# A change to a kernel

A Trainium2 kernel in raw Bass. Each change is traced through the code before it is run; then its result is given, and at the end why.

## The inputs

The reference program's inputs, by name, type and shape:

~~~text
x: float32 [4, 256, 256]
ctx_1024: float32 [4, 4096, 256]
mask_BxS2_bk0: bool [4, 4096]
L0_xattn_g1: float32 [256]
L0_xattn_b1: float32 [256]
L0_xattn_g2: float32 [256]
L0_xattn_b2: float32 [256]
L0_xattn_Wq: float32 [256, 1024]
L0_xattn_Wkv: float32 [256, 2048]
L0_xattn_Wout: float32 [1024, 256]
L0_attn_Wq: float32 [256, 256]
L0_attn_bq: float32 [256]
L0_attn_Wk: float32 [2, 256, 256]
L0_attn_bk: float32 [2, 256]
L0_attn_Wv: float32 [2, 256, 256]
L0_attn_bv: float32 [2, 256]
L0_attn_Wo: float32 [256, 256]
L0_attn_bo: float32 [256]
L0_attn_ln_g: float32 [256]
L0_attn_ln_b: float32 [256]
L0_ffn_Wqkv: float32 [6, 256, 3072]
L0_ffn_q_scale: float32 [6, 64]
L0_ffn_k_scale: float32 [6, 64]
L0_ffn_Wo: float32 [6, 1024, 256]
L0_ffn_ln_g: float32 [6, 256]
L0_ffn_ln_b: float32 [6, 256]
L0_ffn_W1: float32 [6, 256, 1364]
L0_ffn_b1: float32 [6, 1364]
L0_ffn_W2: float32 [6, 682, 256]
L0_ffn_b2: float32 [6, 256]
~~~

## The kernel

This version passes the check below. Parts that the changes do not touch are left out, as marked.

~~~python
from contextlib import ExitStack
import concourse.bass as bass
import numpy as np
from concourse import mybir
F32 = mybir.dt.float32
F32R = mybir.dt.float32r
I32 = mybir.dt.int32
U8 = mybir.dt.uint8
ALU = mybir.AluOpType
ACT = mybir.ActivationFunctionType
AX = mybir.AxisListType
P = 128
B, T, D = 4, 256, 256
S = 4096
H, DH = 16, 64
INNER = H * DH
PAIRS = H // 2
TT = T // P
KD = D // P
CHUNK = 256
# ... lines 21 to 23 left out
LAYERS = 6
FF = int(D * 4 * 2 / 3)
FM = (FF + P - 1) // P
FWIDE = [FF // FM + (m < FF % FM) for m in range(FM)]
FAT = [sum(FWIDE[:m]) for m in range(FM)]
WINDOW = 64
LH, LD = 16, 16
EPS = 1e-5
HIGH, LOW = 0, 1
PARTS = ((HIGH, HIGH), (LOW, HIGH), (HIGH, LOW))
FAR = 3.0e38
# ... lines 35 to 44 left out
R_G1, R_B1, R_G2, R_B2, R_BQ, R_LG, R_LB = (2 * j for j in range(7))
# ... lines 46 to 64 left out
    scale = base[None, :] ** ((t - T // 2) / np.float32(WINDOW // 2))[:, None]
    scale = np.concatenate([scale, scale], -1).astype(np.float32)
    sign = np.where(np.arange(DH) < DH // 2, -1.0, 1.0).astype(np.float32)
    both = [(np.cos(freqs) * s, np.sin(freqs) * sign * s) for s in (-np.float32(QK_SCALE) * scale, 1.0 / scale)]
# ... lines 69 to 73 left out
class Chain:
    def __init__(self, eng, sem, base=0):
        self.eng, self.sem, self.base, self.n = eng, sem, base, 0
    def link(self, ins):
        self.n += 1
        ins.then_inc(self.sem, 1)
        self.eng.wait_ge(self.sem, self.base + self.n)
def hold(eng, sem):
    eng.sem_inc(sem, 1)
def begin_at(eng, count, sems):
    for sem in sems:
# ... lines 85 to 92 left out
        self.cols = self.sb("cols", [P, ROWS])
        self.ident = self.const[:, C_ID:C_ID + P]
# ... lines 95 to 147 left out
        src = io["ffn_b2"].rearrange("(o i) d -> o i d", o=1).broadcast_to([P, LAYERS, D])
        eng.dma_start(self.b2[:, :, :], src).then_inc(self.b2_in, 16)
    def sb(self, name, shape, dt=F32, ctx=None, side=None):
        return (ctx or self.ctx).enter_context(self.nc.sbuf_tensor(name, shape, dt, side=side))
    def banks(self, name, ctx):
        return ctx.enter_context(self.nc.psum_tensor(name, [P, 8, 512], F32))
    def sem(self, name):
        return self.ctx.enter_context(self.nc.semaphore(name))
def cross_attention(k):
    nc, io = k.nc, k.io
    k.place_linear_weights()
    U = 16
    with ExitStack() as ctx:
        sb = lambda name, shape, dt=F32: k.sb(name, shape, dt, ctx)
# ... lines 162 to 164 left out
        wkv = sb("wkv", [P, 2, KD, 2 * INNER], F32R)
# ... lines 166 to 171 left out
        lats = k.y
        lat = sb("lat", [P, TT, D])
        ctx_raw = sb("ctx_raw", [P, KT, D])
        chunk_mask = sb("chunk_mask", [P, CHUNK], U8)
        bias = sb("bias", [P, CHUNK])
        no_bias = sb("no_bias", [P, CHUNK])
        xn = sb("xn", [P, KT, D])
# ... lines 179 to 184 stand in the diff
        prob = sb("prob", [P, TT, H, CHUNK])
# ... lines 186 to 191 stand in the diff
        rstd = sb("rstd", [P, B * TT])
        half = sb("half", [P, B * TT])
        top = sb("top", [P, TT, H])
# ... lines 195 to 199 left out
        total = sb("total", [P, TT, H])
        rtotal = sb("rtotal", [P, TT, H])
        ps = k.banks("ps_cross", ctx)
        PROJ, SCORE, TURN, OUT = 0, 2, 4, 6
        BACK = (PROJ, OUT)
        sem = k.sem
        const_in, x_in, mask_in, w_in = sem("const_in"), sem("x_in"), sem("mask_in"), sem("w_in")
        rows_zero, rows_in, cols_full = sem("rows_zero"), sem("rows_in"), sem("cols_full")
        words_out, words_in, wkv_loaded, w_high, w_split = (
# ... lines 209 to 214 stand in the diff
        p_ready, o_scaled, total_done = sem("p_ready"), sem("o_scaled"), sem("total_done")
        pT_full, pT_done, o_full, oT_done = sem("pT_full"), sem("pT_done"), sem("o_full"), sem("oT_done")
        back_full, back_done = sem("back_full"), sem("back_done")
        fin_ready, fin_full, fin_done = sem("fin_ready"), sem("fin_full"), sem("fin_done")
        x_full, x_done = sem("x_full"), sem("x_done")
        dve_step, pool_step, sp_held, dve_held, pool_held, lats_done = (
            sem(f"cross_{n}") for n in ("dve_step", "pool_step", "sp_held", "dve_held", "pool_held", "lats_done"))
        ctx_dram = io["ctx_1024"].rearrange("b (c t p) d -> (b c) p t d", p=P, t=KT)
        mask_dram = io["mask"].rearrange("b (c n) -> (b c) n", n=CHUNK)
        def attended(eng, b):
            return eng.value_load(word[0:1, bass.ds(b, 1)], min_val=0, max_val=2 ** CHUNKS - 1)
        def chunks(eng, bits, body):
            with eng.Fori(0, CHUNKS // GROUP) as g:
                with eng.If((bits >> (g * GROUP)) & (2 ** GROUP - 1)):
                    with eng.Fori(0, GROUP) as n:
                        c = eng.snap(g * GROUP + n)
                        with eng.If((bits >> c) & 1):
                            body(c)
        block = ctx.enter_context(nc.Block())
        @block.sync
        def _(sp):
# ... lines 236 to 262 left out
            with sp.Fori(1, B + 1) as turn:
                b = turn - 1
                def load(c):
# ... lines 266 to 269 left out
                    sp.wait_ge(bias_done, uc)
# ... lines 271 to 276 left out
        def _(pe):
            u_reg, uc_reg = pe.alloc_register("pe_u"), pe.alloc_register("pe_uc")
# ... lines 279 to 282 left out
            pe.transpose(ps[:, OUT, 0:ROWS], rows[0:ROWS, :], k.ident[0:ROWS, 0:ROWS]).then_inc(cols_full, 1)
            def turn_input(src):
                for kk in range(KD):
# ... lines 286 to 293 stand in the diff
                    for i in range(2):
# ... lines 295 to 309 stand in the diff
                        pair = 2 * j + i
# ... lines 311 to 319 stand in the diff
                pe.wait_ge(s_read, u + 2 * pair)
                for t in range(TT):
                    for i in range(2):
                        head = slice(i * DH, (i + 1) * DH)
# ... lines 324 to 340 stand in the diff
            def turn_probs(u, pair):
                pe.wait_ge(p_ready, u + 2 * pair + 2)
                for t in range(KT):
                    s = 2 * pair + t
                    pe.wait_ge(pT_done, u + (s - 1 if s >= 2 else 0))
                    for i in range(2):
                        for lt in range(TT):
# ... lines 348 to 357 stand in the diff
                    for i in range(2):
                        ins = pe.matmul(ps[i * DH:(i + 1) * DH, OUT + pair % 2, 0:T],
                                        v[:, t, (2 * pair + i) * DH:(2 * pair + i + 1) * DH],
                                        probT[:, pair % 2, t, i * T:(i + 1) * T], start=t == 0, stop=t == KT - 1)
                ins.then_inc(o_full, 2)
            def back(u, part):
                pe.wait_ge(oT_done, u + 8 * (part + 1))
                for t in range(TT):
                    for i in range(4):
                        ins = pe.transpose(ps[:, BACK[part] + t, i * P:(i + 1) * P],
                                           oT[:, 4 * part + i, t * P:(t + 1) * P], k.ident)
                    ins.then_inc(back_full, 4)
            def turn_next(u, more):
                with pe.If(more):
                    uc = pe.snap(uc_reg)
                    pe.wait_ge(xn_ready, uc + U)
# ... lines 374 to 454 stand in the diff
            act.wait_ge(wkv_loaded, 16)
            for part in range(2):
                for kk in range(KD):
# ... lines 458 to 470 stand in the diff
                act.wait_ge(o_scaled, u)
                act.wait_ge(total_done, u)
                act.wait_ge(top_done, u + 8 * (part + 1))
                heads = slice(8 * part, 8 * part + 8)
                act.activation(alpha[:, :, heads], drop[:, :, heads], ACT.Exp).then_inc(alpha_done, U // 2)
            def exps(u, pair):
                for h in (2 * pair, 2 * pair + 1):
                    for t in range(TT):
                        ins = act.activation(prob[:, t, h, :], prob[:, t, h, :], ACT.Exp, bias=new_top[:, t, h:h + 1],
                                             scale=-1.0, accum_out=chunk_sum[:, t, h:h + 1])
                ins.then_inc(p_ready, 2)
            def output_out(u, pair):
                if pair == 0:
# ... lines 484 to 531 stand in the diff
            for r, first in ((u_reg, U), (uc_reg, U), (ln_reg, 4)):
                dve.reg_mov(r, first)
            chain = Chain(dve, dve_step)
            chain.link(dve.memset(no_bias[:, :], 0.0))
            def norm(ch, src, dst, ln, tiles):
# ... lines 537 to 543 left out
                dve.tensor_scalar(var[:, 0:len(tiles)], mv[:, 0:len(tiles), 1], EPS, None, ALU.add).then_inc(ln_var, 1)
# ... lines 545 to 556 left out
            chain.link(dve.tensor_reduce(chunk_any[:, :], mask_rows[:, :].rearrange("b (c n) -> b c n", n=CHUNK), AX.X, ALU.max))
            chain.link(dve.tensor_tensor(chunk_any[:, :], chunk_any[:, :], k.const[0:B, C_BIT:C_BIT + CHUNKS], ALU.mult))
            chain.link(dve.tensor_reduce(word_f[:, :], chunk_any[:, :], AX.X, ALU.add))
# ... lines 560 to 577 stand in the diff
                    dve.wait_ge(k_full, u + 4 * (j + 1))
                    dve.tensor_copy(kT[:, 2 * j:2 * j + 2, :], ps[:, PROJ + j % 2, :].rearrange("p (i n) -> p i n", i=2))\
                        .then_inc(k01_done, U // 2)
            def minima(u, pair, key_bias):
                dve.wait_ge(s_full, u + 2 * (pair + 1))
                hold(dve, dve_held)
                for t in range(TT):
                    for i in range(2):
                        h = 2 * pair + i
                        ins = dve.tensor_tensor_reduce(
                            out=prob[:, t, h, :], in0=ps[:, SCORE + i, t * CHUNK:(t + 1) * CHUNK], in1=key_bias,
                            scale=1.0, scalar=FAR, op0=ALU.add, op1=ALU.min, accum_out=chunk_top[:, t, h:h + 1])
                ins.then_inc(s_read, 2)
# ... lines 591 to 600 left out
            def values_out(u, js):
                dve.wait_ge(o_full, u)
                for j in js:
                    t, part = divmod(j, 2)
                    dve.wait_ge(v_full, u + 4 * (j + 1))
                    dve.tensor_copy(v[:, t, part * 512:(part + 1) * 512], ps[:, PROJ + j % 2, :]).then_inc(v_done, U // 4)
            def probs_out(u, pair):
                if pair >= 2:
                    dve.wait_ge(o_full, u + 2 * (pair - 1))
                for t in range(KT):
                    dve.wait_ge(pT_full, u + 2 * pair + t + 1)
                    dve.tensor_copy(probT[:, pair % 2, t, :], ps[:, TURN + t, :]).then_inc(pT_done, 1)
            def back(u, part):
                for t in range(TT):
                    dve.wait_ge(back_full, u + 4 * (2 * part + t + 1))
                    dve.wait_ge(o_scaled, u + 8 * (part + 1))
                    out = o[:, t, part * 512:(part + 1) * 512]
# ... lines 618 to 624 stand in the diff
                    ch = Chain(dve, dve_step, dve.snap(step_reg))
                    dve.wait_ge(ctx_in, uc + U)
# ... lines 627 to 629 left out
                    dve.reg_add(uc_reg, uc_reg, U)
                    dve.reg_add(ln_reg, ln_reg, 1)
# ... lines 632 to 665 stand in the diff
                    dve.wait_ge(chunk_mask_in, uc)
                    dve.tensor_scalar(bias[:, :], chunk_mask[:, :], -1.0, -FAR, ALU.add, ALU.mult).then_inc(bias_done, U)
                    prepare_next((bits >> c) > 1)
                    ch = Chain(dve, dve_step, dve.snap(step_reg))
                    for pair in range(PAIRS):
                        probs_out(last, pair)
                        if pair == 0:
                            dve.wait_ge(bias_done, uc)
# ... lines 674 to 682 left out
                    back(last, 1)
                    values_out(u, (2, 3))
# ... lines 685 to 711 stand in the diff
            for r, first in ((u_reg, U), (ln_reg, 4)):
                pool.reg_mov(r, first)
            chain = Chain(pool, pool_step)
            pool.memset(rows[:, :], 0.0).then_inc(rows_zero, 1)
            chain.link(pool.memset(half[:, :], -0.5))
            pool.reg_mov(step_reg, chain.n)
# ... lines 718 to 727 stand in the diff
                    .then_inc(o_scaled, U // 2)
                ch.link(pool.tensor_tensor(total[:, :, heads], total[:, :, heads], alpha[:, :, heads], ALU.mult))
            def add_sums(u, part):
                heads = slice(8 * part, 8 * part + 8)
# ... lines 732 to 738 stand in the diff
                    pool.reg_add(ln_reg, ln_reg, 1)
# ... lines 740 to 749 stand in the diff
            pool.tensor_copy(lat[:, :, :], lats[:, 0:TT, :]).then_inc(lat_ready, 1)
            for part in range(2):
                for kk in range(KD):
                    cols = slice(part * INNER, (part + 1) * INNER)
                    pool.wait_ge(w_high, part * KD + kk + 1)
                    pool.tensor_tensor(wkv[:, LOW, kk, cols], wkv_in[:, kk, cols], wkv[:, HIGH, kk, cols], ALU.subtract)\
                        .then_inc(w_split, 1)
            for n in range(2):
# ... lines 758 to 786 stand in the diff
    k.place_layer_weights()
    U = 16
    STEPS = 9
    C = D
    with k.lin_place, ExitStack() as ctx:
        sb = lambda name, shape, dt=F32: k.sb(name, shape, dt, ctx)
        wq, wkv = k.lin_wq, k.lin_wkv
# ... lines 794 to 798 left out
        qT = sb("lin_qT", [P, KD, T])
# ... lines 800 to 809 left out
        ps = k.banks("ps_lin", ctx)
        TURN, QUERY, KV, STATE, OUT, X, TURN_Y = 0, 1, 2, 4, 5, 6, 7
        sem = k.sem
        wo_in, bias_in = sem("lin_wo_in"), sem("lin_bias_in")
        xn_ready, xnT_full, xnT_done = sem("lin_xn_ready"), sem("lin_xnT_full"), sem("lin_xnT_done")
        q_full, q_done, kv_full, kv_done = sem("lin_q_full"), sem("lin_q_done"), sem("lin_kv_full"), sem("lin_kv_done")
# ... lines 816 to 818 left out
        x_full, x_done = sem("lin_x_full"), sem("lin_x_done")
        ln_var, ln_rstd, dve_step, half_set, dve_held = sem("lin_ln_var"), sem("lin_ln_rstd"), sem("lin_dve_step"), sem("lin_half_set"), sem("lin_dve_held")
# ... lines 821 to 956 left out
            def queries_out(u):
                dve.wait_ge(q_full, u + U)
                dve.wait_ge(xnT_done, u + U)
                dve.wait_ge(out_full, u)
                for m in range(KD):
                    ins = dve.scalar_tensor_tensor(out=qT[:, m, :], in0=ps[:, QUERY, m * T:(m + 1) * T],
                                                   scalar=k.cols[:, R_BQ + m:R_BQ + m + 1], in1=xnT[:, m, :],
                                                   op0=ALU.add, op1=ALU.add)
                ins.then_inc(q_done, U)
# ... lines 966 to 1027 left out
def local_layers(k):
    nc = k.nc
    U = 16
    LAYER = B * U
    SLOTS = 12
    with ExitStack() as ctx:
        sb = lambda name, shape, dt=F32: k.sb(name, shape, dt, ctx)
# ... lines 1035 to 1050 left out
        qT = sb("qT_loc", [P, PAIRS, T])
        kT = sb("kT_loc", [P, PAIRS, T])
        prob = sb("prob_loc", [P, H, TT, P])
        top = sb("top_loc", [P, H, TT])
        total = sb("total_loc", [P, H, TT])
        rtotal = sb("rtotal_loc", [P, H, TT])
        pT = sb("pT", [P, 2, 2, TT, P])
        oT = sb("oT_loc", [P, PAIRS, T])
# ... lines 1059 to 1067 left out
        ps = k.banks("ps_loc", ctx)
        DENSE, WIDE_OUT, FFN_OUT, TURN, OUT = 0, 2, 3, 6, 7
# ... lines 1070 to 1072 left out
        sem = k.sem
# ... lines 1074 to 1079 left out
        qk_full, q_done, k_done = sem("qk_full"), sem("loc_q_done"), sem("loc_k_done")
        s_full, s_read, exp_done = sem("loc_s_full"), sem("loc_s_read"), sem("exp_done")
        rtotal_done, p_done = sem("rtotal_done"), sem("p_done")
        dve_held, pe_held = sem("loc_dve_held"), sem("loc_pe_held")
        pT_full, pT_done, o_full, o_done = sem("loc_pT_full"), sem("loc_pT_done"), sem("loc_o_full"), sem("loc_o_done")
# ... lines 1085 to 1201 left out
            def turn_probs(a, pair):
                pe.wait_ge(p_done, a + 2 * pair + 2)
                pe.wait_ge(pT_done, a + 2 * pair)
                for i in range(2):
                    for t in range(TT):
                        at = (i * TT + t) * P
                        ins = pe.transpose(ps[:, TURN, at:at + P], prob[:, 2 * pair + i, t, :], k.ident)
                ins.then_inc(pT_full, 2)
# ... lines 1210 to 1378 left out
            def exps(a, pair):
                act.wait_ge(s_read, a + 2 * (pair + 1))
                for h in (2 * pair, 2 * pair + 1):
                    for t in range(TT):
                        pr = prob[:, h, t, :]
                        ins = act.activation(pr, pr, ACT.Exp, bias=top[:, h, t:t + 1], scale=-1.0,
                                             accum_out=total[:, h, t:t + 1])
                ins.then_inc(exp_done, 2)
            def probs_out(a, pair):
                act.wait_ge(o_full, a + 2 * max(pair - 1, 0))
                act.wait_ge(pT_full, a + 2 * pair + 2)
                act.activation(pT[:, pair % 2, :, :, :].rearrange("p i t q -> p (i t q)"), ps[:, TURN, :],
                               ACT.Copy).then_inc(pT_done, 2)
# ... lines 1392 to 1781 left out
def prepare(nc, inputs):
    arrays, io = {}, {}
    def add(name, a):
        a = np.ascontiguousarray(a)
        arrays[f"in_{name}_dram"] = a
        io[name] = nc.dram_tensor(f"in_{name}_dram", a.shape, mybir.dt.from_np(a.dtype), kind="ExternalInput").ap()
    for name in _INS:
        add(name, inputs[name if name in ("x", "ctx_1024") else f"L0_{name}"])
    add("mask", np.asarray(inputs["mask_BxS2_bk0"]))
    add("const", constants())
    io["out"] = nc.dram_tensor("out_0_dram", (B, T, D), F32, kind="ExternalOutput").ap()
# ... lines 1793 to 1801 left out
~~~

## The check

Each version is built for the chip and then run in the instruction-level simulator with its race detector on. The run must end, and the outputs must be finite and agree with the reference within bounds. A version can fail by a data race, a semaphore race, a deadlock, NaN or inf, wrong values, a read of memory that it has not written, or a refusal by the build. The simulator fills memory that was never written with NaN and refuses most reads of bytes that still belong to an earlier tile.

## Change 1, to the kernel above

~~~diff
--- before.py
+++ after.py
@@ -179,6 +179,8 @@
         inT = sb("inT", [P, KD, CHUNK])
         inT_parts = sb("inT_parts", [P, 2, KD, CHUNK], F32R)
         inT_v = sb("inT_v", [P, 2, KD, CHUNK], F32R)
+        latT = sb("latT", [P, KD, T])
+        latT_parts = sb("latT_parts", [P, 2, KD, T], F32R)
         qT = sb("qT", [P, PAIRS, T])
         kT = sb("kT", [P, PAIRS, CHUNK])
         v = sb("v", [P, KT, INNER])
@@ -186,6 +188,7 @@
         probT = sb("probT", [P, 2, KT, 512])
         oT = sb("oT", [P, PAIRS, T])
         o = sb("o", [P, TT, INNER])
+        o_norm = sb("o_norm", [P, TT, INNER])
         stats = sb("stats", [P, B * TT, 6])
         mv = sb("mv", [P, B * TT, 2])
         var = sb("var", [P, B * TT])
@@ -209,6 +212,7 @@
             sem(n) for n in ("words_out", "words_in", "wkv_loaded", "w_high", "w_split"))
         ctx_in, chunk_mask_in, bias_done = sem("ctx_in"), sem("chunk_mask_in"), sem("bias_done")
         ln_var, ln_rstd, lat_ready, xn_ready = sem("ln_var"), sem("ln_rstd"), sem("lat_ready"), sem("xn_ready")
+        lat_full, lat_high, lat_done = sem("lat_full"), sem("lat_high"), sem("lat_done")
         inT_full, inT_done, high_done, parts_done, inT_copied, q_full, q_done = sem("inT_full"), sem("inT_done"), sem("high_done"), sem("parts_done"), sem("inT_copied"), sem("q_full"), sem("q_done")
         k_full, k01_done, k_done, v_full, v_done = sem("k_full"), sem("k01_done"), sem("k_done"), sem("v_full"), sem("v_done")
         s_full, s_read, top_done, alpha_done = sem("s_full"), sem("s_read"), sem("top_done"), sem("alpha_done")
@@ -286,8 +290,16 @@
                     for t in range(KT):
                         ins = pe.transpose(ps[:, TURN + kk, t * P:(t + 1) * P], src(t, kk), k.ident)
                     ins.then_inc(inT_full, U // KD)
+            def turn_lat(u, turn):
+                pe.wait_ge(s_read, u)
+                pe.wait_ge(lat_ready, turn)
+                for kk in range(KD):
+                    for t in range(TT):
+                        ins = pe.transpose(ps[:, SCORE + kk, t * P:(t + 1) * P], lat[:, t, kk * P:(kk + 1) * P], k.ident)
+                ins.then_inc(lat_full, 1)
             def project_q(u, turn):
-                pe.wait_ge(inT_done, u + U)
+                pe.wait_ge(lat_done, turn)
+                pe.wait_ge(v_done, u)
                 for j in range(4):
                     if j >= 2:
                         pe.wait_ge(q_done, turn * 4 + j - 1)
@@ -295,15 +307,13 @@
                         pair = 2 * j + i
                         for kk in range(KD):
                             ins = pe.matmul(ps[:, PROJ + j % 2, i * T:(i + 1) * T], wq[:, kk, pair * P:(pair + 1) * P],
-                                            inT[:, kk, :], start=kk == 0, stop=kk == KD - 1)
+                                            latT[:, kk, :], start=kk == 0, stop=kk == KD - 1)
                     ins.then_inc(q_full, 1)
-            def keys(u, turn):
-                pe.wait_ge(parts_done, u + U)
+            def keys(u, src, free):
                 pe.wait_ge(w_split, KD)
                 for j in range(4):
                     if j < 2:
-                        pe.wait_ge(q_done, turn * 4 + 3 + j)
-                        pe.wait_ge(v_done, u - 4 + 4 * j)
+                        free(j)
                     else:
                         pe.wait_ge(k01_done, u + 8 * (j - 1))
                     for i in range(2):
@@ -311,9 +321,17 @@
                         for n, (w, x) in enumerate(PARTS):
                             for kk in range(KD):
                                 ins = pe.matmul(ps[:, PROJ + j % 2, i * CHUNK:(i + 1) * CHUNK],
-                                                wkv[:, w, kk, pair * P:(pair + 1) * P], inT_parts[:, x, kk, :],
+                                                wkv[:, w, kk, pair * P:(pair + 1) * P], src[:, x, kk, :],
                                                 start=n + kk == 0, stop=n + kk == len(PARTS) + KD - 2)
                     ins.then_inc(k_full, U // 4)
+            def lat_keys(u, turn):
+                keys(u, latT_parts, lambda j: pe.wait_ge(q_done, turn * 4 + 3 + j))
+            def chunk_keys(u, uc, turn):
+                pe.wait_ge(parts_done, uc)
+                def free(j):
+                    pe.wait_ge(fin_done, turn * 4 - 1 + j)
+                    pe.wait_ge(v_done, u - 4 + 4 * j)
+                keys(u, inT_parts, free)
             def scores(u, pair):
                 if pair % 2 == 0:
                     pe.wait_ge(k01_done if pair < 4 else k_done, u + 8 * (pair // 2 % 2 + 1))
@@ -324,17 +342,16 @@
                         ins = pe.matmul(ps[:, SCORE + i, t * CHUNK:(t + 1) * CHUNK],
                                         qT[head, pair, t * P:(t + 1) * P], kT[head, pair, :], start=True, stop=True)
                 ins.then_inc(s_full, 2)
-            def values(u, js):
+            def values(u, js, src):
                 for j in js:
                     t, part = divmod(j, 2)
                     if j == 0:
                         pe.wait_ge(w_split, 2 * KD)
-                        pe.wait_ge(inT_copied, u + U)
                     if j >= 2:
                         pe.wait_ge(v_done, u + 4 * (j - 1))
                     for n, (w, x) in enumerate(PARTS):
                         for kk in range(KD):
-                            ins = pe.matmul(ps[:, PROJ + j % 2, :], inT_v[:, x, kk, t * P:(t + 1) * P],
+                            ins = pe.matmul(ps[:, PROJ + j % 2, :], src[:, x, kk, t * P:(t + 1) * P],
                                             wkv[:, w, kk, INNER + part * 512:INNER + (part + 1) * 512],
                                             start=n + kk == 0, stop=n + kk == len(PARTS) + KD - 2)
                     ins.then_inc(v_full, U // 4)
@@ -348,10 +365,11 @@
                             ins = pe.transpose(ps[:, TURN + t, (i * TT + lt) * P:(i * TT + lt + 1) * P],
                                                prob[:, lt, 2 * pair + i, t * P:(t + 1) * P], k.ident)
                     ins.then_inc(pT_full, 1)
-            def weigh(u, pair):
+            def weigh(u, pair, turn):
                 if pair == 0:
                     pe.wait_ge(v_done, u + U)
                     pe.wait_ge(back_done, u)
+                    pe.wait_ge(x_done, turn * 2)
                 pe.wait_ge(pT_done, u + 2 * pair + 2)
                 pe.wait_ge(oT_done, u + (2 * (pair - 1) if pair >= 2 else 0))
                 for t in range(KT):
@@ -374,81 +392,94 @@
                     pe.wait_ge(pT_done, u)
                     turn_input(lambda t, kk: xn[:, t, kk * P:(kk + 1) * P])
                     pe.reg_add(uc_reg, uc_reg, U)
-            def turn_latents(turn):
-                pe.wait_ge(lat_ready, turn)
-                turn_input(lambda t, kk: lat[:, t, kk * P:(kk + 1) * P])
-            turn_latents(1)
-            pe.wait_ge(w_in, 32)
-            pe.wait_ge(words_in, 16)
-            with pe.Fori(1, B + 1) as turn:
-                b = turn - 1
-                bits = attended(pe, b)
-                u = pe.snap(u_reg)
-                pe.wait_ge(v_done, u)
-                pe.wait_ge(back_done, u)
-                project_q(u, turn)
-                keys(u, turn)
-                for pair in range(PAIRS):
-                    scores(u, pair)
-                    if pair == 1:
-                        turn_next(u, bits > 0)
-                    if pair in (3, 5, 6):
-                        values(u, {3: (0, 1), 5: (2,), 6: (3,)}[pair])
-                pe.reg_add(u_reg, u_reg, U)
-                def step(c):
-                    u, last = pe.snap(u_reg), pe.snap(pe.snap(u_reg) - U)
-                    keys(u, turn)
-                    for pair in range(PAIRS):
-                        turn_probs(last, pair)
-                        scores(u, pair)
-                        if pair:
-                            weigh(last, pair - 1)
-                        if pair == 6:
-                            pe.wait_ge(k_done, u + U)
-                            back(last, 0)
-                    weigh(last, PAIRS - 1)
-                    turn_next(u, (bits >> c) > 1)
-                    pe.wait_ge(back_done, last + 8)
-                    values(u, (0, 1))
-                    back(last, 1)
-                    values(u, (2, 3))
-                    pe.reg_add(u_reg, u_reg, U)
-                chunks(pe, bits, step)
-                u, last = pe.snap(u_reg), pe.snap(pe.snap(u_reg) - U)
+            def attend(u, last, turn):
                 for pair in range(PAIRS):
                     turn_probs(last, pair)
+                    scores(u, pair)
                     if pair:
-                        weigh(last, pair - 1)
-                    if pair == 5:
-                        pe.wait_ge(v_done, u)
+                        weigh(last, pair - 1, turn)
+                    if pair == 6:
+                        pe.wait_ge(k_done, u + U)
                         back(last, 0)
-                weigh(last, PAIRS - 1)
-                back(last, 1)
-                with pe.If(turn < B):
-                    pe.wait_ge(pT_done, u)
-                    turn_latents(turn + 1)
+                weigh(last, PAIRS - 1, turn)
+            def finish(turn):
                 for j in range(4):
-                    t, part = divmod(j, 2)
-                    pe.wait_ge(fin_ready, turn * 2 + t + 1)
-                    if j < 2:
-                        pe.wait_ge(back_done, u)
-                    else:
+                    part, t = divmod(j, 2)
+                    if j % 2 == 0:
+                        pe.wait_ge(fin_ready, turn * 2 + part + 1)
+                    if j >= 2:
                         pe.wait_ge(fin_done, turn * 4 + j - 1)
                     for i in range(4):
-                        ins = pe.transpose(ps[:, PROJ + j % 2, i * P:(i + 1) * P],
-                                           o[:, t, (4 * part + i) * P:(4 * part + i + 1) * P], k.ident)
+                        ins = pe.transpose(ps[:, PROJ + t, i * P:(i + 1) * P],
+                                           o_norm[:, t, (4 * part + i) * P:(4 * part + i + 1) * P], k.ident)
                     ins.then_inc(fin_full, 1)
                 for t in range(TT):
-                    pe.wait_ge(fin_done, turn * 4 + 2 * (t + 1))
+                    pe.wait_ge(fin_done, turn * 4 + t + 3)
                     for pair in range(PAIRS):
                         ins = pe.matmul(ps[:, OUT + t, 0:D], oT[:, pair, t * P:(t + 1) * P], wout[:, pair, :],
                                         start=pair == 0, stop=pair == PAIRS - 1)
                     ins.then_inc(x_full, 1)
-                pe.wait_ge(x_done, turn * 2 + 2)
+            turn_lat(U, 1)
+            pe.wait_ge(w_in, 32)
+            pe.wait_ge(words_in, 16)
+            project_q(U, 1)
+            lat_keys(U, 1)
+            pe.wait_ge(lat_done, 1)
+            for pair in range(PAIRS):
+                scores(U, pair)
+                if pair == 1:
+                    turn_next(U, attended(pe, 0) > 0)
+                if pair == 3:
+                    values(U, (0, 1), latT_parts)
+            values(U, (2, 3), latT_parts)
+            turn_lat(2 * U, 2)
+            pe.reg_mov(u_reg, 2 * U)
+            def batch(turn, bits):
+                def step(c):
+                    u, last = pe.snap(u_reg), pe.snap(pe.snap(u_reg) - U)
+                    uc = pe.snap(uc_reg)
+                    chunk_keys(u, uc, turn)
+                    pe.wait_ge(lat_done, turn + 1)
+                    attend(u, last, turn)
+                    turn_next(u, (bits >> c) > 1)
+                    pe.wait_ge(back_done, last + 8)
+                    pe.wait_ge(inT_copied, uc)
+                    values(u, (0, 1), inT_v)
+                    back(last, 1)
+                    values(u, (2, 3), inT_v)
+                    pe.reg_add(u_reg, u_reg, U)
+                chunks(pe, bits, step)
+            with pe.Fori(1, B) as turn:
+                batch(turn, attended(pe, turn - 1))
+                u, last = pe.snap(u_reg), pe.snap(pe.snap(u_reg) - U)
+                project_q(u, turn + 1)
+                lat_keys(u, turn + 1)
+                attend(u, last, turn)
+                turn_next(u, attended(pe, turn) > 0)
+                pe.wait_ge(back_done, last + 8)
+                values(u, (0, 1), latT_parts)
+                back(last, 1)
+                values(u, (2, 3), latT_parts)
+                pe.wait_ge(v_done, u + U)
+                finish(turn)
+                turn_lat(u + U, turn + 2)
+                pe.reg_add(u_reg, u_reg, U)
+            batch(B, attended(pe, B - 1))
+            last = pe.snap(pe.snap(u_reg) - U)
+            for pair in range(PAIRS):
+                turn_probs(last, pair)
+                if pair:
+                    weigh(last, pair - 1, B)
+                if pair == 6:
+                    pe.wait_ge(v_done, pe.snap(u_reg))
+                    back(last, 0)
+            weigh(last, PAIRS - 1, B)
+            back(last, 1)
+            pe.wait_ge(back_done, pe.snap(u_reg))
+            finish(B)
         @block.scalar
         def _(act):
-            u_reg = act.alloc_register("act_u")
-            act.reg_mov(u_reg, U)
+            u_reg, uc_reg = act.alloc_register("act_u"), act.alloc_register("act_uc")
             act.dma_start(wq[:, :, :], io["xattn_Wq"].rearrange("(k p) n -> p k n", p=P)).then_inc(w_in, 16)
             act.dma_start(wkv_in[:, :, :], io["xattn_Wkv"].rearrange("(k p) n -> p k n", p=P)).then_inc(wkv_loaded, 16)
             act.dma_start(wout[:, :, :], io["xattn_Wout"].rearrange("(k p) n -> p k n", p=P)).then_inc(w_in, 16)
@@ -458,13 +489,20 @@
                     cols = slice(part * INNER, (part + 1) * INNER)
                     act.activation(wkv[:, HIGH, kk, cols], wkv_in[:, kk, cols], ACT.Copy).then_inc(w_high, 1)
             act.wait_ge(words_in, 16)
+            def queries_out(u, turn):
+                act.wait_ge(s_full, u)
+                for j in range(4):
+                    act.wait_ge(q_full, turn * 4 + j + 1)
+                    act.activation(qT[:, 2 * j:2 * j + 2, :], ps[:, PROJ + j % 2, :].rearrange("p (g n) -> p g n", g=2),
+                                   ACT.Copy, scale=-float(DH) ** -0.5).then_inc(q_done, 1)
             def keys_out(u):
                 act.wait_ge(s_full, u)
                 for j in (2, 3):
                     act.wait_ge(k_full, u + 4 * (j + 1))
                     act.activation(kT[:, 2 * j:2 * j + 2, :], ps[:, PROJ + j % 2, :].rearrange("p (i n) -> p i n", i=2),
                                    ACT.Copy).then_inc(k_done, U // 2)
-                act.wait_ge(parts_done, u + U)
+            def copy_parts(u, uc):
+                act.wait_ge(parts_done, uc)
                 act.wait_ge(v_full, u)
                 act.activation(inT_v[:, :, :, :], inT_parts[:, :, :, :], ACT.Copy).then_inc(inT_copied, U)
             def drops(u, part):
@@ -484,48 +522,56 @@
                     act.wait_ge(back_full, u)
                 act.wait_ge(o_full, u + 2 * (pair + 1))
                 act.activation(oT[:, pair, :], ps[:, OUT + pair % 2, 0:T], ACT.Copy).then_inc(oT_done, 2)
-            with act.Fori(1, B + 1) as turn:
-                b = turn - 1
-                u = act.snap(u_reg)
-                act.wait_ge(s_full, u)
+            def attend(u, last):
+                for pair in range(3):
+                    output_out(last, pair)
+                drops(u, 0)
+                for pair in range(4):
+                    exps(u, pair)
+                    output_out(last, pair + 3)
+                output_out(last, PAIRS - 1)
+                drops(u, 1)
+                for pair in range(4, PAIRS):
+                    exps(u, pair)
+            def finish(turn):
                 for j in range(4):
-                    act.wait_ge(q_full, turn * 4 + j + 1)
-                    act.activation(qT[:, 2 * j:2 * j + 2, :], ps[:, PROJ + j % 2, :].rearrange("p (g n) -> p g n", g=2),
-                                   ACT.Copy, scale=-float(DH) ** -0.5).then_inc(q_done, 1)
+                    part, t = divmod(j, 2)
+                    act.wait_ge(fin_full, turn * 4 + j + 1)
+                    act.activation(oT[:, 4 * part:4 * part + 4, t * P:(t + 1) * P],
+                                   ps[:, PROJ + t, :].rearrange("p (i n) -> p i n", i=4), ACT.Copy).then_inc(fin_done, 1)
+            queries_out(U, 1)
+            keys_out(U)
+            for part in range(2):
+                drops(U, part)
+                for pair in range(4 * part, 4 * part + 4):
+                    exps(U, pair)
+            act.reg_mov(u_reg, 2 * U)
+            act.reg_mov(uc_reg, 2 * U)
+            def batch(turn):
+                def step(c):
+                    u, last = act.snap(u_reg), act.snap(act.snap(u_reg) - U)
+                    keys_out(u)
+                    copy_parts(u, act.snap(uc_reg))
+                    attend(u, last)
+                    act.reg_add(u_reg, u_reg, U)
+                    act.reg_add(uc_reg, uc_reg, U)
+                chunks(act, attended(act, turn - 1), step)
+            with act.Fori(1, B) as turn:
+                batch(turn)
+                u, last = act.snap(u_reg), act.snap(act.snap(u_reg) - U)
+                queries_out(u, turn + 1)
                 keys_out(u)
-                for part in range(2):
-                    drops(u, part)
-                    for pair in range(4 * part, 4 * part + 4):
-                        exps(u, pair)
-                act.wait_ge(x_full, turn * 2)
+                attend(u, last)
+                act.wait_ge(back_full, u)
+                finish(turn)
+                act.wait_ge(x_full, turn * 2 + 2)
                 act.reg_add(u_reg, u_reg, U)
-                def step(c):
-                    u = act.snap(u_reg)
-                    last = act.snap(act.snap(u_reg) - U)
-                    keys_out(u)
-                    for pair in range(3):
-                        output_out(last, pair)
-                    drops(u, 0)
-                    for pair in range(4):
-                        exps(u, pair)
-                        output_out(last, pair + 3)
-                    output_out(last, PAIRS - 1)
-                    drops(u, 1)
-                    for pair in range(4, PAIRS):
-                        exps(u, pair)
-                    act.reg_add(u_reg, u_reg, U)
-                chunks(act, attended(act, b), step)
-                last = act.snap(act.snap(u_reg) - U)
-                for pair in range(PAIRS):
-                    output_out(last, pair)
-                for j in range(4):
-                    t, part = divmod(j, 2)
-                    act.wait_ge(fin_full, turn * 4 + j + 1)
-                    if j == 0:
-                        act.wait_ge(back_full, act.snap(u_reg))
-                    act.activation(oT[:, 4 * part:4 * part + 4, t * P:(t + 1) * P],
-                                   ps[:, PROJ + j % 2, :].rearrange("p (i n) -> p i n", i=4), ACT.Copy)\
-                        .then_inc(fin_done, 1)
+            batch(B)
+            last = act.snap(act.snap(u_reg) - U)
+            for pair in range(PAIRS):
+                output_out(last, pair)
+            act.wait_ge(back_full, act.snap(u_reg))
+            finish(B)
         @block.vector
         def _(dve):
             u_reg, uc_reg, ln_reg, step_reg = (dve.alloc_register(f"dve_{n}") for n in ("u", "uc", "ln", "step"))
@@ -560,18 +606,29 @@
             dve.tensor_copy(word_col[:, :], word_f[:, :]).then_inc(words_out, 1)
             dve.wait_ge(cols_full, 1)
             chain.link(dve.tensor_copy(k.cols[:, :], ps[:, OUT, 0:ROWS]))
-            def input_out(u, g, bb):
+            def input_out(u, uc):
                 dve.wait_ge(k_full, u)
-                dve.wait_ge(inT_copied, u)
+                dve.wait_ge(inT_copied, uc - U)
                 for kk in range(KD):
-                    dve.wait_ge(inT_full, u + 8 * (kk + 1))
-                    dve.tensor_scalar(inT[:, kk, :], ps[:, TURN + kk, 0:CHUNK], k.cols[:, g + kk:g + kk + 1],
-                                      k.cols[:, bb + kk:bb + kk + 1], ALU.mult, ALU.add).then_inc(inT_done, U // KD)
-                dve.wait_ge(inT_done, u + U)
+                    dve.wait_ge(inT_full, uc - U + 8 * (kk + 1))
+                    dve.tensor_scalar(inT[:, kk, :], ps[:, TURN + kk, 0:CHUNK], k.cols[:, R_G1 + kk:R_G1 + kk + 1],
+                                      k.cols[:, R_B1 + kk:R_B1 + kk + 1], ALU.mult, ALU.add).then_inc(inT_done, U // KD)
+                dve.wait_ge(inT_done, uc)
                 dve.tensor_copy(inT_parts[:, HIGH, :, :], inT[:, :, :]).then_inc(high_done, U)
-                dve.wait_ge(high_done, u + U)
+                dve.wait_ge(high_done, uc)
                 dve.tensor_tensor(inT_parts[:, LOW, :, :], inT[:, :, :], inT_parts[:, HIGH, :, :], ALU.subtract)\
                     .then_inc(parts_done, U)
+            def lat_out(ch, turn):
+                dve.wait_ge(lat_full, turn)
+                hold(dve, dve_held)
+                for kk in range(KD):
+                    ins = dve.tensor_scalar(latT[:, kk, :], ps[:, SCORE + kk, 0:T], k.cols[:, R_G2 + kk:R_G2 + kk + 1],
+                                            k.cols[:, R_B2 + kk:R_B2 + kk + 1], ALU.mult, ALU.add)
+                ch.link(ins)
+                dve.tensor_copy(latT_parts[:, HIGH, :, :], latT[:, :, :]).then_inc(lat_high, 1)
+                dve.wait_ge(lat_high, turn)
+                dve.tensor_tensor(latT_parts[:, LOW, :, :], latT[:, :, :], latT_parts[:, HIGH, :, :], ALU.subtract)\
+                    .then_inc(lat_done, 1)
             def keys_out(u):
                 dve.wait_ge(s_full, u)
                 for j in (0, 1):
@@ -618,7 +675,7 @@
                     dve.tensor_tensor(out, ps[:, BACK[part] + t, :], out, ALU.add).then_inc(back_done, 4)
             def input_next(u, more):
                 with dve.If(more):
-                    input_out(dve.snap(u + U), R_G1, R_B1)
+                    input_out(dve.snap(u + U), dve.snap(uc_reg))
             def prepare_next(more):
                 with dve.If(more):
                     uc, ln = dve.snap(uc_reg), dve.snap(ln_reg)
@@ -632,34 +689,43 @@
                     done(ch)
             def done(ch):
                 dve.reg_add(step_reg, step_reg, ch.n)
-            input_out(U, R_G2, R_B2)
+            def normalise(ch, u, turn, part):
+                heads = slice(8 * part, 8 * part + 8)
+                dve.wait_ge(total_done, u - 8 + 8 * part)
+                dve.wait_ge(back_done, u - 8 + 8 * part)
+                hold(dve, dve_held)
+                ch.link(dve.reciprocal(rtotal[:, :, heads], total[:, :, heads]))
+                cols = slice(part * 512, (part + 1) * 512)
+                to_head = o_norm[:, :, cols].rearrange("p t (h d) -> p t h d", d=DH)
+                dve.tensor_tensor(to_head, o[:, :, cols].rearrange("p t (h d) -> p t h d", d=DH),
+                                  rtotal[:, :, heads].unsqueeze(3).broadcast_to([P, TT, 8, DH]), ALU.mult).then_inc(fin_ready, 1)
+            def add_x(turn):
+                for t in range(TT):
+                    dve.wait_ge(x_full, turn * 2 + t + 1)
+                    xt = k.x[:, bass.ds((turn - 1) * TT + t, 1), :].rearrange("p o d -> p (o d)")
+                    dve.tensor_tensor(xt, ps[:, OUT + t, 0:D], xt, ALU.add).then_inc(x_done, 1)
+            lat_out(chain, 1)
             latents(2, range(TT, B * TT))
+            dve.wait_ge(words_in, 16)
+            chain.link(dve.memset(top[:, :, :], FAR))
             dve.reg_mov(step_reg, chain.n)
-            dve.wait_ge(words_in, 16)
-            with dve.Fori(1, B + 1) as turn:
-                b = turn - 1
-                u = dve.snap(u_reg)
-                ch = Chain(dve, dve_step, dve.snap(step_reg))
-                dve.wait_ge(p_ready, u)
-                hold(dve, dve_held)
-                ch.link(dve.memset(top[:, :, :], FAR))
-                done(ch)
-                bits = attended(dve, b)
-                keys_out(u)
-                prepare_next(bits > 0)
-                ch = Chain(dve, dve_step, dve.snap(step_reg))
-                for pair in range(PAIRS):
-                    minima(u, pair, no_bias[:, :])
-                    if pair == 3:
-                        running(ch, u, 0)
-                        hold(dve, dve_held)
-                        input_next(u, bits > 0)
-                        values_out(u, (0, 1))
-                    if pair in (5, 6):
-                        values_out(u, (2,) if pair == 5 else (3,))
-                running(ch, u, 1)
-                done(ch)
-                dve.reg_add(u_reg, u_reg, U)
+            first_bits = attended(dve, 0)
+            keys_out(U)
+            prepare_next(first_bits > 0)
+            ch = Chain(dve, dve_step, dve.snap(step_reg))
+            for pair in range(PAIRS):
+                minima(U, pair, no_bias[:, :])
+                if pair == 3:
+                    running(ch, U, 0)
+                    hold(dve, dve_held)
+                    input_next(U, first_bits > 0)
+                    values_out(U, (0, 1))
+            running(ch, U, 1)
+            values_out(U, (2, 3))
+            lat_out(ch, 2)
+            done(ch)
+            dve.reg_mov(u_reg, 2 * U)
+            def batch(turn, bits):
                 def step(c):
                     u, last, uc = dve.snap(u_reg), dve.snap(dve.snap(u_reg) - U), dve.snap(uc_reg)
                     keys_out(u)
@@ -685,27 +751,45 @@
                     done(ch)
                     dve.reg_add(u_reg, u_reg, U)
                 chunks(dve, bits, step)
-                last = dve.snap(dve.snap(u_reg) - U)
+            with dve.Fori(1, B) as turn:
+                batch(turn, attended(dve, turn - 1))
+                bits = attended(dve, turn)
+                u, last = dve.snap(u_reg), dve.snap(dve.snap(u_reg) - U)
+                ch = Chain(dve, dve_step, dve.snap(step_reg))
+                ch.link(dve.memset(top[:, :, :], FAR))
+                done(ch)
+                keys_out(u)
+                prepare_next(bits > 0)
+                ch = Chain(dve, dve_step, dve.snap(step_reg))
                 for pair in range(PAIRS):
                     probs_out(last, pair)
-                back(last, 0)
+                    minima(u, pair, no_bias[:, :])
+                    if pair == 3:
+                        running(ch, u, 0)
+                    if pair == 6:
+                        back(last, 0)
+                        normalise(ch, u, turn, 0)
+                running(ch, u, 1)
+                values_out(u, (0, 1))
                 back(last, 1)
-                u = dve.snap(u_reg)
-                ch = Chain(dve, dve_step, dve.snap(step_reg))
-                dve.wait_ge(total_done, u)
-                dve.wait_ge(back_done, u)
-                ch.link(dve.reciprocal(rtotal[:, :, :], total[:, :, :]))
-                for t in range(TT):
-                    by_head = o[:, t, :].rearrange("p (h d) -> p h d", d=DH)
-                    dve.tensor_tensor(by_head, by_head, rtotal[:, t, :].unsqueeze(2).broadcast_to([P, H, DH]), ALU.mult)\
-                        .then_inc(fin_ready, 1)
-                with dve.If(turn < B):
-                    input_out(u, R_G2, R_B2)
-                for t in range(TT):
-                    dve.wait_ge(x_full, turn * 2 + t + 1)
-                    xt = k.x[:, bass.ds(b * TT + t, 1), :].rearrange("p o d -> p (o d)")
-                    dve.tensor_tensor(xt, ps[:, OUT + t, 0:D], xt, ALU.add).then_inc(x_done, 1)
+                normalise(ch, u, turn, 1)
+                values_out(u, (2, 3))
+                input_next(u, bits > 0)
+                lat_out(ch, turn + 2)
+                add_x(turn)
                 done(ch)
+                dve.reg_add(u_reg, u_reg, U)
+            batch(B, attended(dve, B - 1))
+            u, last = dve.snap(u_reg), dve.snap(dve.snap(u_reg) - U)
+            ch = Chain(dve, dve_step, dve.snap(step_reg))
+            for pair in range(PAIRS):
+                probs_out(last, pair)
+                if pair == 6:
+                    back(last, 0)
+                    normalise(ch, u, B, 0)
+            back(last, 1)
+            normalise(ch, u, B, 1)
+            add_x(B)
         @block.gpsimd
         def _(pool):
             u_reg, ln_reg, step_reg = (pool.alloc_register(f"pool_{n}") for n in ("u", "ln", "step"))
@@ -718,10 +802,12 @@
             def root(ln, n):
                 pool.wait_ge(ln_var, ln + 1)
                 pool.tensor_tensor(rstd[:, 0:n], var[:, 0:n], half[:, 0:n], ALU.pow).then_inc(ln_rstd, 1)
-            def rescale(ch, u, part):
+            def rescale(ch, u, part, turn=None):
                 heads = slice(8 * part, 8 * part + 8)
                 pool.wait_ge(alpha_done, u + 8 * (part + 1))
                 pool.wait_ge(back_done, pool.snap(u - 8 + 8 * part))
+                if turn is not None:
+                    pool.wait_ge(fin_ready, turn * 2 + part + 1)
                 hold(pool, pool_held)
                 by_head = o[:, :, part * 512:(part + 1) * 512].rearrange("p t (h d) -> p t h d", d=DH)
                 pool.tensor_tensor(by_head, by_head, alpha[:, :, heads].unsqueeze(3).broadcast_to([P, TT, 8, DH]), ALU.mult)\
@@ -732,7 +818,7 @@
                 pool.wait_ge(p_ready, u + 8 * (part + 1))
                 pool.tensor_tensor(total[:, :, heads], total[:, :, heads], chunk_sum[:, :, heads], ALU.add)\
                     .then_inc(total_done, U // 2)
-            def chunk_body(ch, u, more, last=None):
+            def chunk_body(ch, u, more, last=None, turn=None):
                 with pool.If(more):
                     ln = pool.snap(ln_reg)
                     root(ln, KT)
@@ -740,10 +826,13 @@
                 if last is not None:
                     add_sums(last, 1)
                 pool.wait_ge(total_done, u)
-                rescale(ch, u, 0)
+                rescale(ch, u, 0, turn)
                 add_sums(u, 0)
-                rescale(ch, u, 1)
-                pool.reg_add(u_reg, u_reg, U)
+                rescale(ch, u, 1, turn)
+            def next_latents(turn):
+                pool.wait_ge(lat_full, turn - 1)
+                hold(pool, pool_held)
+                pool.tensor_copy(lat[:, :, :], lats[:, bass.ds(((turn - 1) & (B - 1)) * TT, TT), :]).then_inc(lat_ready, 1)
             for n in range(2):
                 root(n, TT)
             pool.wait_ge(lats_done, 1)
@@ -758,29 +847,31 @@
                 root(2 + n, (B - 1) * TT)
             pool.wait_ge(lats_done, 2)
             pool.wait_ge(words_in, 16)
-            with pool.Fori(1, B + 1) as turn:
-                b = turn - 1
-                ch = Chain(pool, pool_step, pool.snap(step_reg))
-                u = pool.snap(u_reg)
-                pool.wait_ge(fin_full, turn * 4)
-                pool.wait_ge(fin_ready, turn * 2)
-                hold(pool, pool_held)
-                pool.memset(total[:, :, :], 0.0)
-                ch.link(pool.memset(o[:, :, :], 0.0))
-                bits = attended(pool, b)
-                with pool.If(turn < B):
-                    pool.wait_ge(inT_full, u + U)
-                    hold(pool, pool_held)
-                    pool.tensor_copy(lat[:, :, :], lats[:, bass.ds((turn & (B - 1)) * TT, TT), :]).then_inc(lat_ready, 1)
-                chunk_body(ch, u, bits > 0)
-                pool.reg_add(step_reg, step_reg, ch.n)
+            ch = Chain(pool, pool_step, pool.snap(step_reg))
+            pool.memset(total[:, :, :], 0.0)
+            ch.link(pool.memset(o[:, :, :], 0.0))
+            next_latents(2)
+            chunk_body(ch, U, attended(pool, 0) > 0)
+            pool.reg_add(step_reg, step_reg, ch.n)
+            pool.reg_mov(u_reg, 2 * U)
+            def batch(bits):
                 def step(c):
                     ch = Chain(pool, pool_step, pool.snap(step_reg))
                     u = pool.snap(u_reg)
                     chunk_body(ch, u, (bits >> c) > 1, pool.snap(u - U))
+                    pool.reg_add(u_reg, u_reg, U)
                     pool.reg_add(step_reg, step_reg, ch.n)
                 chunks(pool, bits, step)
-                add_sums(pool.snap(pool.snap(u_reg) - U), 1)
+            with pool.Fori(1, B) as turn:
+                batch(attended(pool, turn - 1))
+                ch = Chain(pool, pool_step, pool.snap(step_reg))
+                u = pool.snap(u_reg)
+                next_latents(turn + 2)
+                chunk_body(ch, u, attended(pool, turn) > 0, pool.snap(u - U), turn)
+                pool.reg_add(u_reg, u_reg, U)
+                pool.reg_add(step_reg, step_reg, ch.n)
+            batch(attended(pool, B - 1))
+            add_sums(pool.snap(pool.snap(u_reg) - U), 1)
 N_ROW_DMAS = 7 + KINDS
 def linear_attention(k):
     nc, io = k.nc, k.io
~~~

### Trace

1. Hunks in order.
   - SBUF: adds `latT`, `latT_parts` and `o_norm` (2 + 4 + 8 KiB per partition).
   - Semaphores: adds `lat_full`, `lat_high`, `lat_done`.
   - PE: `turn_lat` into SCORE banks 2 and 3; `project_q` reads `latT`; `keys` takes a source and a `free` callback; `values` takes a source and loses `pe.wait_ge(inT_copied, u + U)`; `weigh` gains an `x_done` wait; new prologue, `batch`, `attend`, `finish`.
   - ACT: `queries_out`, `copy_parts`, `attend`, `finish`; `keys_out` loses its tail copy.
   - DVE: `input_out` by `uc`, `lat_out`, `normalise` into `o_norm`, `add_x`, new prologue.
   - Pool: `rescale` waits `fin_ready`; `next_latents`; the zeroing of `o` and `total` happens once.

2. Space and operands. Growth is 14 KiB per partition, and the other buffers are partly left out, so no total can be formed. The `latT_parts` writes are DVE to SBUF, and `o_norm` is SBUF in and out. PE writes only PSUM. Nothing here is illegal by engine or memory.

3. Latent counters. The `begin_at` list is left out; the old first trips (u = 16, turn = 1) imply `s_read` = 16, `q_done` = 4, `fin_done` = 4, `x_done` = 2. `turn_lat(U, 1)` waits `lat_ready` 1, and `lat_out(chain, 1)` gives `lat_done` 1. `next_latents(2)` waits `lat_full` 1. In the loop, turn 1 calls `next_latents(3)` (waits `lat_full` 2), and turn 3 calls `next_latents(5)`, index 4 & 3 = 0, harmless. `batch(B)` waits `lat_done` 5, and the turn 3 `lat_out(ch, 5)` supplies it.

4. Does `lat_out` overwrite `latT_parts` under a reader? It waits `lat_full`, raised by transposes issued after `values(u, (2, 3), latT_parts)`. The Trainium skill (TensorE page) states that MATMULs start and complete in program order, so the readers are finished. SCORE is reused only after `lat_done` in `step`, in `project_q` and in the prologue.

5. Chunk counters. `input_next` reads `uc_reg` after `prepare_next` has advanced it: 32 the first time. `input_out` then waits `inT_full` 24 and 32, and `parts_done` reaches 32. PE's `uc_reg` is 32 after its first `turn_next`, and ACT's is set to `2 * U`. With no attended chunk none of these advances, so they agree.

6. End of a batch, turn 1. `normalise(ch, u, turn, 0)` waits `total_done` u-8 and `back_done` u-8, then raises `fin_ready` to 3, exactly what `rescale(ch, u, 0, 1)` awaits. Part 1 gives 4. `top` = FAR makes alpha the means of clearing `o` and `total`; the body of `running` is left out.

7. `finish`. Transposes follow `pe.wait_ge(v_done, u + U)`, so PROJ is free. The x matmul for t = 0 waits `fin_done` turn*4+3, covering j = 0, 1, 2, hence both halves of column block 0; t = 1 waits all four. ACT waits `back_full` u before rewriting `oT`, and `x_full` turn*2+2 before the next rewrite. OUT is free because `fin_ready` for part 1 follows `back_done` u.

8. Can the loop's `attend` cycle? DVE `back(last, 0)` at pair 6 needs `oT_done` last+8, that is, output pair 3 on ACT, which comes after `drops(u, 0)`. That needs `top_done` u+8 from DVE's `running` at pair 3, earlier in DVE's stream. No cycle in the printed lines.

9. PROJ use by `values` inside the loop. `attend` has `pe.wait_ge(k_done, u + U)` at pair 6, then `pe.wait_ge(back_done, last + 8)`. Key reads and back reads of banks 0 and 1 are both ended before `values(u, (0, 1), latT_parts)`.

10. The same question in the prologue, where there is no `attend`. `lat_keys(U, 1)` writes j = 2 into bank 0 and j = 3 into bank 1. ACT's `keys_out` reads both (`for j in (2, 3)`, `ps[:, PROJ + j % 2, :]`) and raises `k_done` to 24 and 32. PE then runs scores 0 to 3, and at `if pair == 3:` issues `values(U, (0, 1), latT_parts)`, writing banks 0 and 1 again. Which wait puts ACT's reads first?

11. Candidates on PE. In `scores`, the wait is `k01_done if pair < 4 else k_done`: pair 0 waits `k01_done` 24 and pair 2 waits `k01_done` 32, both raised by DVE for j = 0 and 1. `k_done` is first awaited at pair 4, after the values matmuls. Pair 3 waits `s_read` 22, raised by DVE minima of pairs 0 to 2, which depend on scores and not on ACT. Inside `values`, j = 0 waits only `w_split` 2*KD (Pool, weights; the ACT casts behind it precede the key copies), and j = 1 waits nothing.

12. Other indirect paths. `lat_keys` waits `q_done` 7 and 8, earlier ACT work than the key copies. `turn_next(U, ...)` at pair 1 waits, if chunks are attended, `xn_ready` and `pT_done` 16, an initial value. The full normalisation lines are left out, but the printed ACT stream places no normalisation between `queries_out(U, 1)` and the key copies, nor any increment after them that PE awaits before pair 4.

13. Why the old code was ordered. Its `values` at pair 3 waited `inT_copied` u+U. ACT raised that in `keys_out` after both `k_done` copies, in its strict FIFO, so the wait also covered PROJ. The diff removes it from `values`; `step` restores it separately, the loop is covered by `k_done` at pair 6, and the prologue has no replacement.

14. Consequence. PE writing banks 0 and 1 is unordered with ACT reading them on the same 128 partitions. The Trainium skill's PSUM page calls simultaneous access of two engines to one bank and quadrant a collision and says the hardware does not arbitrate. ACT's two copies would probably finish during DVE's minima, so values may come out right, but timing is not an order.

15. Forecast. The remaining handoffs (`latT_parts`, `o_norm`, `oT`, `lat`) close by named waits. The missing order in the prologue is present on every schedule and is met early, before any output. The race detector should report PSUM banks 0 and 1, PE write against ACT read.

Verdict before the run: it fails with a data race (chance of passing: 7 in 100).

### Result

The version failed with a data race.

~~~text
PsumBankConflict: PSUM bank conflict (core 0): PE WRITE(ps_cross) and the earlier Activation READ(ps_cross) both use PSUM bank 0, partitions 0-31, and nothing orders them: the earlier instruction is Activation instruction #12 and engine PE is only synchronized with Activation instructions through #11.
Prior Instruction I-1921 : ACT Activation out=[dt.float32@kT_set+1024:[[2048, 128], [1, 512]]] in=[dt.float32@ps_cross_set:[[4096, 128], [1, 512]], 0, 1, 0] func=ActivationFunctionType.Copy  update:S[k_done]+=8
Current Instruction I-333 :  PE Matmult wait:S[w_split]>=4 out=[dt.float32@ps_cross_set:[[4096, 128], [1, 512]]] in=[dt.float32r@wkv_set+1024:[[8192, 128], [1, 512]], dt.float32r@latT_parts_set:[[1024, 128], [1, 128]]] start_tensor_calc=True stop_tensor_calc=False tile_size=(128, 128) tile_position=(0, 0) 
~~~

## Trying a fix

Step 11 found this fault. I-1921, `ACT` reading `ps_cross` bank 0 and adding 8 to `k_done`, is the j = 2 key copy; I-333, PE waiting `w_split` >= 4, is the first matmul of the prologue's `values(U, (0, 1), latT_parts)`. PE needs `k_done` 32 before it.

~~~diff
--- before.py
+++ after.py
@@ -431,4 +431,5 @@
                     turn_next(U, attended(pe, 0) > 0)
                 if pair == 3:
+                    pe.wait_ge(k_done, 2 * U)
                     values(U, (0, 1), latT_parts)
             values(U, (2, 3), latT_parts)
~~~

`k_done` starts at 16 and gains 8 per copy, so 32 covers the reads of banks 0 and 1. All four `k_full` increments precede the wait on PE, and the copies need nothing later from it, so no cycle arises. The loop and `step` already wait for `k_done` at pair 6. The main risk is a second fault hidden in the rewritten handoffs or left-out lines, such as `running`, which follows `top`'s reset without its old `p_ready` wait. Chance of passing: 76 in 100.

The patched version passed the check.

The run confirms that `k_done` 32 closes the reported pair and that no second fault appears in the simulator; the patched version was not run on a chip. The patch cures the fault and keeps all of the change. It gives up starting the bank 0 values before the j = 3 copy has left bank 1. The forecast's start of 16 for `k_done` rests on the left-out `begin_at` list.

## Why change 1 failed

In the passing kernel, `pe.wait_ge(inT_copied, u + U)` in `values` protected these lines, since ACT raised that count after both key copies.

The deciding rule, stated by the message and the Trainium skill's PSUM page, is that two engines must not use one bank and quadrant unordered. That page says the hardware does not arbitrate, so an overlap on a chip raises an error and spoils data. Whether timing would make them overlap is not run.

The trace in hindsight. Steps 10 and 11 decided it, and step 13 correctly names the removed `inT_copied` wait as the old protection. The recount holds: `k01_done` 24 and 32, `s_read` 22, `q_done` 7 and 8, `w_split` 4, and 2 + 4 + 8 = 14 KiB.

Step 11's "depend on scores and not on ACT" is too wide: the scores read `qT`, which ACT's `queries_out` writes. That is ACT work before the key copies, so the minima still order nothing after those copies. Step 12 rested partly on left-out normalisation lines; the message confirms that no path there orders the pair. Step 14's "would probably finish during DVE's minima" is a guess, not run. Step 6 leaned on the unseen body of `running`, and step 3 on the left-out `begin_at` list. The patched version settles in the simulator the doubts about counters and cycles. Step 15 names no second fault, and the run showed none.

To carry over. When a wait is removed from a shared helper because its named buffer is no longer read, list every PSUM bank and SBUF buffer that the same wait also protected through the signalling engine's order. Then check each caller of the helper, the peeled prologue included, for another wait that covers those accesses.
